# FFN set-up phase: double-buffered PSUM for the row sums and low-rank projections, an unrolled TensorE loop, and work moved from VectorE to GpSimd

A Trainium2 kernel in raw Bass, reviewed for correctness before it was run.

## The reference

~~~python
import numpy as np
import jax
import jax.numpy as jnp
def _softmax(x, axis=-1):
    return jax.nn.softmax(x, axis=axis)
def _gelu(x):
    return jax.nn.gelu(x, approximate=True)
def _silu(x):
    return jax.nn.silu(x)
def _sigmoid(x):
    return jax.nn.sigmoid(x)
def _layernorm(x, axis=-1, eps=1e-05):
    m = jnp.mean(x, axis=axis, keepdims=True)
    v = jnp.var(x, axis=axis, keepdims=True)
    return (x - m) / jnp.sqrt(v + eps)
def _scatter_add(tgt, idx, src, axis=0):
    return tgt.at[idx].add(src)
def _segment_sum(src, seg, n):
    return jax.ops.segment_sum(src, seg, n)
kernel_name = 'mk_recurrent_d1_jaxref_r8_95ae8a'
def setup_inputs(seed: int=0):
    np.random.seed(seed)
    _w = jnp.asarray
    def _L0_attn_setup():
        import jax, jax.numpy as jnp
        import numpy as np
        D_MODEL, N_HEADS, LATENT, ROPE = (512, 128, 64, 64)
        HEAD_DIM = D_MODEL // N_HEADS
        B, S = (2, 128)
        key = jax.random.key(seed)
        ks = jax.random.split(key, 9)
        def w(k, i, o):
            return jax.random.normal(k, (i, o), dtype=jnp.float32) * (1.0 / np.sqrt(i))
        return {'x': jax.random.normal(ks[0], (B, S, D_MODEL), dtype=jnp.float32), 'Wq_down': w(ks[1], D_MODEL, LATENT), 'Wq_up': w(ks[2], LATENT, N_HEADS * HEAD_DIM), 'Wq_rope': w(ks[3], D_MODEL, N_HEADS * ROPE), 'Wkv_down': w(ks[4], D_MODEL, LATENT), 'Wk_up': w(ks[5], LATENT, N_HEADS * HEAD_DIM), 'Wv_up': w(ks[6], LATENT, N_HEADS * HEAD_DIM), 'Wk_rope': w(ks[7], D_MODEL, ROPE), 'Wo': w(ks[8], N_HEADS * HEAD_DIM, D_MODEL)}
    _L0_attn_in = _L0_attn_setup()
    def _L0_ffn_setup():
        import jax, jax.numpy as jnp
        import numpy as np
        LORA_SCALING = 1.0 / 2.0
        def _qlora_linear(x, wq, A, B):
            w = jnp.tile(wq, (1, 4))
            base = x @ w.T
            lora = x @ A.T @ B.T
            return base + lora * LORA_SCALING
        key = jax.random.key(seed)
        ks = jax.random.split(key, 10)
        d, h, r = (512, 1376, 2)
        return {'x': jax.random.normal(ks[0], (16, 1, d), dtype=jnp.float32), 'w1q': jax.random.normal(ks[1], (h, d // 4), dtype=jnp.float32) * 0.02, 'a1': jax.random.normal(ks[2], (r, d), dtype=jnp.float32) * 0.02, 'b1': jax.random.normal(ks[3], (h, r), dtype=jnp.float32) * 0.02, 'w3q': jax.random.normal(ks[4], (h, d // 4), dtype=jnp.float32) * 0.02, 'a3': jax.random.normal(ks[5], (r, d), dtype=jnp.float32) * 0.02, 'b3': jax.random.normal(ks[6], (h, r), dtype=jnp.float32) * 0.02, 'w2q': jax.random.normal(ks[7], (d, h // 4), dtype=jnp.float32) * 0.02, 'a2': jax.random.normal(ks[8], (r, h), dtype=jnp.float32) * 0.02, 'b2': jax.random.normal(ks[9], (d, r), dtype=jnp.float32) * 0.02}
    _L0_ffn_in = _L0_ffn_setup()
    _d = {'L0_attn_x': _L0_attn_in['x'], 'L0_attn_Wq_down': _L0_attn_in['Wq_down'], 'L0_attn_Wq_up': _L0_attn_in['Wq_up'], 'L0_attn_Wq_rope': _L0_attn_in['Wq_rope'], 'L0_attn_Wkv_down': _L0_attn_in['Wkv_down'], 'L0_attn_Wk_up': _L0_attn_in['Wk_up'], 'L0_attn_Wv_up': _L0_attn_in['Wv_up'], 'L0_attn_Wk_rope': _L0_attn_in['Wk_rope'], 'L0_attn_Wo': _L0_attn_in['Wo'], 'L0_ffn_w1q': _L0_ffn_in['w1q'], 'L0_ffn_a1': _L0_ffn_in['a1'], 'L0_ffn_b1': _L0_ffn_in['b1'], 'L0_ffn_w3q': _L0_ffn_in['w3q'], 'L0_ffn_a3': _L0_ffn_in['a3'], 'L0_ffn_b3': _L0_ffn_in['b3'], 'L0_ffn_w2q': _L0_ffn_in['w2q'], 'L0_ffn_a2': _L0_ffn_in['a2'], 'L0_ffn_b2': _L0_ffn_in['b2']}
    _x0 = _d['L0_attn_x']
    _d['L0_attn_x'] = jax.random.normal(jax.random.fold_in(jax.random.key(seed), 1), (8, 256, 512), dtype=_x0.dtype)
    del _x0
    return _d
def reference(L0_attn_x, L0_attn_Wq_down, L0_attn_Wq_up, L0_attn_Wq_rope, L0_attn_Wkv_down, L0_attn_Wk_up, L0_attn_Wv_up, L0_attn_Wk_rope, L0_attn_Wo, L0_ffn_w1q, L0_ffn_a1, L0_ffn_b1, L0_ffn_w3q, L0_ffn_a3, L0_ffn_b3, L0_ffn_w2q, L0_ffn_a2, L0_ffn_b2):
    def _L0_attn_ref(x, Wq_down, Wq_up, Wq_rope, Wkv_down, Wk_up, Wv_up, Wk_rope, Wo):
        import jax, jax.numpy as jnp
        import numpy as np
        D_MODEL, N_HEADS, LATENT, ROPE = (512, 128, 64, 64)
        HEAD_DIM = D_MODEL // N_HEADS
        B, S = (2, 128)
        b, s, _ = x.shape
        c_q = x @ Wq_down
        c_kv = x @ Wkv_down
        q_c = (c_q @ Wq_up).reshape(b, s, N_HEADS, HEAD_DIM)
        q_r = (x @ Wq_rope).reshape(b, s, N_HEADS, ROPE)
        k_c = (c_kv @ Wk_up).reshape(b, s, N_HEADS, HEAD_DIM)
        v_c = (c_kv @ Wv_up).reshape(b, s, N_HEADS, HEAD_DIM)
        k_r = x @ Wk_rope
        scale = jnp.asarray((HEAD_DIM + ROPE) ** 0.5, x.dtype)
        scores = (jnp.einsum('bqhd,bkhd->bhqk', q_c, k_c) + jnp.einsum('bqhd,bkd->bhqk', q_r, k_r)) / scale
        attn = jax.nn.softmax(scores, axis=-1)
        out = jnp.einsum('bhqk,bkhd->bqhd', attn, v_c)
        out = out.reshape(b, s, N_HEADS * HEAD_DIM)
        return out @ Wo
    def _L0_ffn_ref(x, w1q, a1, b1, w3q, a3, b3, w2q, a2, b2):
        import jax, jax.numpy as jnp
        import numpy as np
        LORA_SCALING = 1.0 / 2.0
        def _qlora_linear(x, wq, A, B):
            w = jnp.tile(wq, (1, 4))
            base = x @ w.T
            lora = x @ A.T @ B.T
            return base + lora * LORA_SCALING
        gate = jax.nn.silu(_qlora_linear(x, w1q, a1, b1))
        up = _qlora_linear(x, w3q, a3, b3)
        return _qlora_linear(gate * up, w2q, a2, b2)
    x = L0_attn_x
    xn = _layernorm(x, axis=-1)
    s = _L0_attn_ref(xn, L0_attn_Wq_down, L0_attn_Wq_up, L0_attn_Wq_rope, L0_attn_Wkv_down, L0_attn_Wk_up, L0_attn_Wv_up, L0_attn_Wk_rope, L0_attn_Wo)
    g = _silu(_L0_ffn_ref(xn, L0_ffn_w1q, L0_ffn_a1, L0_ffn_b1, L0_ffn_w3q, L0_ffn_a3, L0_ffn_b3, L0_ffn_w2q, L0_ffn_a2, L0_ffn_b2))
    x = x + s * g
    return x
_drawn_inputs = setup_inputs
def setup_inputs(seed=0):
    import zlib
    import numpy as np
    out = dict(_drawn_inputs(seed))
    spreads = {}
    factors = {}
    for name, (base, spread) in spreads.items():
        noise = np.random.default_rng([zlib.crc32(name.encode()), seed]).standard_normal(out[name].shape)
        drawn = base * np.exp(spread * noise) if base else spread * noise
        out[name] = jnp.asarray(drawn.astype(out[name].dtype))
    for name, factor in factors.items():
        out[name] = (out[name] * factor).astype(out[name].dtype)
    return out
~~~

## The kernel before

This version passed the check below.

Parts that the change does not touch are left out, as marked.

~~~python
import concourse.bass as bass
from concourse import mybir
from contextlib import ExitStack
F32 = mybir.dt.float32
F32R = mybir.dt.float32r
ALU = mybir.AluOpType
ACT = mybir.ActivationFunctionType
AX = mybir.AxisListType
B, S, D = 8, 256, 512
T = B * S
H, HD, LAT, ROPE = 128, 4, 64, 64
KD = D // 128
GH = 16
G = H // GH
SH = 4
NS = GH // SH
NT = G * B
SCALE = float(HD + ROPE) ** -0.5
FF = 1376
RANK = 2
FB = FF // 4
FR = [128, 128, FB - 256]
CH = 512
NC = T // CH
EPS = 1e-5
def hold(eng, passed, semaphore, value):
    eng.wait_ge(semaphore, value)
    eng.sem_inc(passed, 1)
def wait(eng, semaphore, value):
    if not (isinstance(value, int) and value <= 0):
        eng.wait_ge(semaphore, value)
# ... lines 32 to 35 left out
def over_chunks_more(eng, body):
# ... lines 37 to 39 left out
    body(NC - 1, False)
def load_attention(sp, o_dram, num, den, c, nd_loaded):
    for kt in range(KD):
        for n, dst in enumerate((num, den)):
            sp.dma_start(dst[:, kt, :],
                         o_dram[2 * kt:2 * kt + 2, :, bass.ds(c * CH, CH)]
                         .rearrange("g (j r) n -> (g j) r n", j=SH)[:, 16 * n:16 * n + 16, :]).then_inc(nd_loaded, 16)
def attn_ffn_layer(nc, x, wq_down, wq_up, wq_rope, wkv_down, wk_up, wv_up, wk_rope, wo,
                   w1qT, a1T, b1T, w3qT, a3T, b3T, w2qT, a2T, b2T, out):
    v_dram = nc.dram_tensor("v_scratch", [T, H * HD], F32, kind="Internal").ap()
    o_dram = nc.dram_tensor("o_scratch", [G, 128, T], F32, kind="Internal").ap()
# ... lines 51 to 53 left out
    with top:
        def sb(ctx, name, shape, dt=F32):
            return ctx.enter_context(nc.sbuf_tensor(name, shape, dt))
        def sem(name):
            return top.enter_context(nc.semaphore(name))
# ... lines 59 to 83 left out
def project_inputs(nc, sb, sem, passed, x_tok, wq_down, wkv_down, wk_rope, wv_up, wq_up, wk_up, v_dram,
                   xh, xl, cT, krh, krlh, up_all, ident, w_stage, wh, wl, wq_rope, w_staged, w_hi, w_ready,
                   vs, v_stored):
    NTL = CH // 128
    ctx = ExitStack()
    with ctx:
# ... lines 90 to 101 left out
        tp = [ctx.enter_context(nc.psum_tensor(f"tp{i}", [128, 512], F32)) for i in range(2)]
        cp = ctx.enter_context(nc.psum_tensor("cp", [128, CH], F32))
        kp = ctx.enter_context(nc.psum_tensor("kp", [128, CH], F32))
        vp = [ctx.enter_context(nc.psum_tensor(f"vp{i}", [128, 512], F32)) for i in range(2)]
# ... lines 106 to 133 left out
        def _(sp):
# ... lines 135 to 140 left out
            for c in range(1, NC):
                sp.dma_start(x_in[:, c * NTL:(c + 1) * NTL, :],
                             x_tok[:, c * NTL:(c + 1) * NTL, :]).then_inc(x_loaded[c], 16)
            sp.wait_ge(zeroed, 2)
            sp.dma_start(up_all[0:64, :, 0:64], wq_up.rearrange("p (g n) -> p g n", g=G)).then_inc(up_loaded, 16)
            sp.dma_start(up_all[64:128, :, 64:128], wk_up.rearrange("p (g n) -> p g n", g=G)).then_inc(up_loaded, 16)
# ... lines 147 to 155 left out
        def _(pool):
            nc.gpsimd.memset(ident[:, :], 0.0).then_inc(zeroed, 1)
            nc.gpsimd.memset(up_all[:, :, :], 0.0).then_inc(zeroed, 1)
            pool.wait_ge(zeroed, 2)
            nc.gpsimd.affine_select(out=ident[:, :], in_=ident[:, :], compare_op=ALU.not_equal, fill=1.0,
                                    base=0, pattern=[[-1, 128]], channel_multiplier=1).then_inc(ident_ready, 1)
            pool.wait_ge(ident_ready, 1)
            pool.wait_ge(ws_hi, 1)
            nc.gpsimd.tensor_tensor(wsl[:, :, :], ws[:, :, :], wsh[:, :, :], ALU.subtract).then_inc(ws_ready, 1)
            for s in range(NS):
                pool.wait_ge(w_staged[s], 16)
                nc.gpsimd.tensor_copy(wh[:, s], w_stage[:, s]).then_inc(w_hi, 1)
                pool.wait_ge(w_hi, s + 1)
                nc.gpsimd.tensor_tensor(wl[:, s], w_stage[:, s], wh[:, s], ALU.subtract).then_inc(w_ready, 1)
        @block.scalar
        def _(act):
            def hi_transposed(c, i):
                act.wait_ge(transposed, c * NTL + i + 1)
                nc.scalar.activation(xh[:, :, bass.ds(c * CH + i * 128, 128)],
                                     tp[i % 2][:, :].rearrange("p (k n) -> p k n", k=KD),
                                     ACT.Copy).then_inc(xh_done, 1)
            def body(c, more):
                act.wait_ge(c_done, c + 1)
                wait(act, v_done, c * NTL)
                nc.scalar.activation(cc[:, :], cp[:, :], ACT.Copy).then_inc(cc_ready, 1)
                act.wait_ge(kr_done, c + 1)
                nc.scalar.activation(krh[:, bass.ds(c * CH, CH)], kp[:, :], ACT.Copy).then_inc(krh_done, 1)
                nc.scalar.activation(krlh[64:128, bass.ds(c * CH, CH)], kp[64:128, :], ACT.Copy).then_inc(krl_done, 1)
                act.wait_ge(cc_ready, c + 1)
                nc.scalar.activation(cT[:, bass.ds(c * CH, CH)], cc[:, :], ACT.Copy)
                for i in range(NTL):
# ... lines 187 to 190 left out
                    if i == 0:
                        wait(act, v_stored, 16 * c)
                    nc.scalar.activation(vs[:, i, :], vp[i % 2][:, :], ACT.Copy).then_inc(vs_ready, 1)
            act.wait_ge(var_ready, 1)
            nc.scalar.activation(std[:, 0:NTL], var[:, 0:NTL], ACT.Sqrt).then_inc(std_ready, 1)
            act.wait_ge(small_loaded, 80)
            nc.scalar.activation(wsh[:, :, :], ws[:, :, :], ACT.Copy).then_inc(ws_hi, 1)
            for i in range(NTL):
                hi_transposed(0, i)
# ... lines 200 to 203 left out
        def _(dve):
# ... lines 205 to 227 left out
            def normalise(c):
                wait(dve, transposed, c * NTL)
                for i in range(NTL):
                    n = c * NTL + i
                    nc.vector.tensor_scalar(xn[:, i, :], x_in[:, bass.ds(n, 1), :].rearrange("p a d -> p (a d)"),
                                            mv[:, bass.ds(n, 1), 0:1].rearrange("p a o -> p (a o)"),
                                            rs[:, 3, bass.ds(n, 1)], ALU.subtract, ALU.mult).then_inc(xn_ready, 1)
            def lo_transposed(c, i):
                dve.wait_ge(xh_done, c * NTL + i + 1)
                xs = bass.ds(c * CH + i * 128, 128)
                nc.vector.tensor_tensor(xl[:, :, xs], tp[i % 2][:, :].rearrange("p (k n) -> p k n", k=KD),
                                        xh[:, :, xs], ALU.subtract).then_inc(xl_done, 1)
            def body(c, more):
                if more:
                    normalise(c + 1)
                dve.wait_ge(krh_done, c + 1)
                nc.vector.tensor_tensor(krlh[0:64, bass.ds(c * CH, CH)], kp[0:64, :],
                                        krh[0:64, bass.ds(c * CH, CH)], ALU.subtract).then_inc(krl_done, 1)
                if more:
                    for i in range(NTL):
# ... lines 248 to 255 left out
        def _(pe):
            pe.wait_ge(ident_ready, 1)
            pe.wait_ge(small_loaded, 80)
            def transpose(c, i):
                pe.wait_ge(xn_ready, c * NTL + i + 1)
                if i < 2:
                    wait(pe, xl_done, c * NTL)
                else:
                    pe.wait_ge(xl_done, c * NTL + i - 1)
# ... lines 265 to 268 left out
            def body(c, more):
                pe.wait_ge(xl_done, (c + 1) * NTL)
                pe.wait_ge(ws_ready, 1)
                xs = bass.ds(c * CH, CH)
                wait(pe, cc_ready, c)
                for dst, lo, done in ((cp, 0, c_done), (kp, 128, kr_done)):
                    if lo:
                        wait(pe, krl_done, 2 * c)
                    for k in range(KD):
                        for n, (w, xx) in enumerate(((wsh, xh), (wsh, xl), (wsl, xh))):
# ... lines 279 to 282 left out
                for i in range(NTL):
# ... lines 284 to 286 left out
                    if i < 2:
                        wait(pe, vs_ready, c * NTL)
                    else:
                        pe.wait_ge(vs_ready, c * NTL + i - 1)
# ... lines 291 to 295 left out
def attention(nc, sb, sem, passed, xh, xl, cT, krh, krlh, w_stage, wh, wl, wq_rope, w_staged, w_hi, w_ready,
              up_all, ident, v_dram, o_dram, v_stored):
    KC = 64 + 3 * HD * SH
    ctx = ExitStack()
    with ctx:
# ... lines 301 to 312 left out
        st = ctx.enter_context(nc.psum_tensor("st", [128, 2, SH, S], F32))
        sx = ctx.enter_context(nc.psum_tensor("sx", [128, 2, 512], F32))
        pj = ctx.enter_context(nc.psum_tensor("pj", [128, 2, S], F32))
        ob = ctx.enter_context(nc.psum_tensor("ob", [128, 2, S], F32))
# ... lines 317 to 350 left out
        def _(sp):
# ... lines 352 to 374 left out
            def body(t, first, stage):
                for s in range(NS):
# ... lines 377 to 389 left out
                    if stage is not None:
                        hold(sp, passed, w_ready, stage * NS + s + 1)
                        sp.dma_start(w_stage[:, s], wq_rope[bass.ds(stage + 1, 1), s].rearrange("a p (k n) -> (a p) k n", k=KD)).then_inc(w_staged[s], 16)
            sp.sem_inc(o_stored, 16)
            sp.wait_ge(init_done, 6)
            for zeroed in slot_zeroed:
                sp.wait_ge(zeroed, 1)
            sp.wait_ge(v_stored, 16 * NC)
            load_v(0, 0)
            load_content(0, 0)
# ... lines 400 to 422 left out
        def _(pool):
            def copy_up(g):
                nc.gpsimd.tensor_copy(up[:, :], up_all[:, bass.ds(g, 1), :].rearrange("p a n -> p (a n)")).then_inc(up_ready, 1)
            copy_up(0)
            nc.gpsimd.memset(slot1[:, 2:4, :, :].bitcast(F32), 0.0).then_inc(slot_zeroed[1], 1)
# ... lines 428 to 432 left out
            def refill(g, s):
                hold(pool, passed, w_hi, g * NS + s + 1)
                nc.gpsimd.tensor_tensor(wl[:, s], w_stage[:, s], wh[:, s], ALU.subtract).then_inc(w_ready, 1)
            def body(t, b, first, refill_g):
                if refill_g is not None:
# ... lines 438 to 490 left out
        def _(act):
            def content_hi(tt):
                act.wait_ge(content_done, tt + 1)
                nc.scalar.activation(content[64:128, 1, :], ob[64:128, 1, :], ACT.Copy)
                nc.scalar.activation(content[:, 0, :], ob[:, 1, :], ACT.Copy).then_inc(ct_hi, 1)
            def body(t, first, last, more, refill_g):
                for s in range(NS if not last else 3):
                    u = t * NS + s
                    has_v = not first or s >= 3
                    if s == NS - 1 and not first:
                        act.wait_ge(av_done, t * NS)
                        act.wait_ge(o_stored, 16 * t)
                        nc.scalar.activation(o_sb[:, :], ob[:, 0, :], ACT.Copy).then_inc(o_evac, 1)
                    for kt in range(2):
                        if has_v:
                            v = u - 3
                            act.wait_ge(st_done, 2 * v + kt + 1)
                            if kt == 0 and not (first and s == 3):
                                act.wait_ge(av_done, v)
                            nc.scalar.activation(probs[:, kt], st[:, kt], ACT.Exp, scale=SCALE).then_inc(exp_done, 1)
                        if s == NS - 1 and kt == 0 and more:
                            for n in range(NS):
                                act.wait_ge(ct_in[n], 80 * (t + 1))
                            content_hi(t + 1)
                    if not last:
# ... lines 516 to 518 left out
                        for e in range(2):
                            nc.scalar.activation(slot1[0:64, s, e:SH:2, :], pj[64 * e:64 * e + 64, :, :],
                                                 ACT.Copy).then_inc(qh_done, 1)
                    if refill_g is not None:
                        act.wait_ge(w_staged[s], 16 * (refill_g + 1))
                        nc.scalar.activation(wh[:, s], w_stage[:, s], ACT.Copy).then_inc(w_hi, 1)
            content_hi(0)
            act.wait_ge(init_done, 6)
            for zeroed in slot_zeroed:
                act.wait_ge(zeroed, 1)
            body(0, True, False, True, None)
            with act.Fori(1, B - 1) as b:
# ... lines 531 to 541 left out
            act.wait_ge(o_stored, 16 * NT)
            nc.scalar.activation(o_sb[:, :], ob[:, 0, :], ACT.Copy).then_inc(o_evac, 1)
        @block.vector
        def _(dve):
            def content_lo(tt):
                dve.wait_ge(ct_hi, tt + 1)
                for lo, piece in ((0, 1), (64, 2)):
                    nc.vector.tensor_tensor(content[lo:lo + 64, piece, :], ob[lo:lo + 64, 1, :],
                                            content[lo:lo + 64, 0, :], ALU.subtract).then_inc(ct_lo, 1)
            def body(t, first, last, more):
                for s in range(NS if not last else 2):
# ... lines 553 to 570 left out
                    if not last:
                        for e in range(2):
                            dve.wait_ge(qh_done, 2 * u + e + 1)
                            nc.vector.tensor_tensor(slot2[64:128, s, e:SH:2, :], pj[64 * e:64 * e + 64, :, :],
                                                    slot1[0:64, s, e:SH:2, :], ALU.subtract).then_inc(ql_done, 1)
            nc.vector.memset(slot1[:, 0:2, :, :].bitcast(F32), 0.0).then_inc(slot_zeroed[0], 1)
            content_lo(0)
            iterations(dve, body)
        @block.tensor
        def _(pe):
# ... lines 581 to 584 left out
            def transpose_max(s, v):
                pe.wait_ge(max_done, v * SH + SH)
                nc.tensor.transpose(sx[0:SH * 2, 0, 0:128], mx[:, s, :], ident[:, :]).then_inc(mt_done, 1)
            def scores(s, v, first, between=None):
                pe.wait_ge(ql_done, 2 * v + 2)
# ... lines 590 to 670 left out
            pe.wait_ge(init_done, 6)
            for zeroed in slot_zeroed:
                pe.wait_ge(zeroed, 1)
            pe.wait_ge(ct_lo, 2)
            iterations(pe, body)
def finish(nc, sb, sem, passed, x_tok, xh, xl, o_dram, wo, w1qT, a1T, b1T, w3qT, a3T, b3T, w2qT, a2T, b2T, out_tok):
    ctx = ExitStack()
    with ctx:
        NR = len(FR)
        w13h = sb(ctx, "w13h", [128, 2, FF], F32R)
        w13l = sb(ctx, "w13l", [128, 2, FF], F32R)
        w2h = sb(ctx, "w2h", [128, NR, D], F32R)
        w2l = sb(ctx, "w2l", [128, NR, D], F32R)
        woh = sb(ctx, "woh", [128, KD, D], F32R)
        wol = sb(ctx, "wol", [128, KD, D], F32R)
        b13 = sb(ctx, "b13", [96, 2, FF], F32R)
        lr = sb(ctx, "lr", [96, T], F32R)
        sh = sb(ctx, "sh", [128, T], F32R)
        sl = sb(ctx, "sl", [128, T], F32R)
        a2 = sb(ctx, "a2", [128, NR, 4, 32])
        b2 = sb(ctx, "b2", [128, D])
        num = sb(ctx, "num", [128, KD, CH])
        den = sb(ctx, "den", [128, KD, CH])
        nd_loaded = sem("nd_loaded")
        recip = sem("recip_done")
        setup_ffn(nc, sb, sem, passed, xh, xl, wo, w1qT, a1T, b1T, w3qT, a3T, b3T, w2qT, a2T, b2T,
                  w13h, w13l, w2h, w2l, woh, wol, b13, lr, sh, sl, a2, b2, o_dram, num, den, nd_loaded, recip)
        ffn_and_output(nc, sb, sem, passed, x_tok, xh, xl, o_dram, w13h, w13l, w2h, w2l, woh, wol, b13, lr, sh, sl,
                       a2, b2, num, den, nd_loaded, recip, out_tok)
def setup_ffn(nc, sb, sem, passed, xh, xl, wo, w1qT, a1T, b1T, w3qT, a3T, b3T, w2qT, a2T, b2T,
              w13h, w13l, w2h, w2l, woh, wol, b13, lr, sh, sl, a2, b2, o_dram, num, den, nd_loaded, recip):
    NR = len(FR)
    FH = FF // 2
    ctx = ExitStack()
    with ctx:
        raw13 = sb(ctx, "raw13", [128, 2, FF])
        raw2 = sb(ctx, "raw2", [128, NR, D])
        rawo = sb(ctx, "rawo", [128, KD, D])
        rawb = sb(ctx, "rawb", [96, 2, FH])
        rawa = sb(ctx, "rawa", [128, KD, 2 * RANK])
        la = sb(ctx, "la", [128, KD, 96])
        lah = sb(ctx, "lah", [128, KD, 96], F32R)
        lal = sb(ctx, "lal", [128, KD, 96], F32R)
        one = sb(ctx, "one", [128, 128])
        oner = sb(ctx, "oner", [128, 128], F32R)
        lrt = sb(ctx, "lrt", [96, CH], F32R)
        sp_ = ctx.enter_context(nc.psum_tensor("sump", [128, CH], F32))
        lp = ctx.enter_context(nc.psum_tensor("lp", [96, CH], F32))
        loaded = [sem(f"fl{i}") for i in range(5)]
        zeroed = sem("f_zeroed")
        pads = sem("f_pads")
        eye = sem("f_eye")
        la_ready = sem("f_la_ready")
        la_hi = sem("f_la_hi")
        la_split = sem("f_la_split")
        hi = sem("f_hi")
        lo = sem("f_lo")
        sum_done = sem("f_sum_done")
        lp_done = sem("f_lp_done")
        sh_done = sem("f_sh_done")
        sl_done = sem("f_sl_done")
        lrh_done = sem("f_lrh_done")
        lr_done = sem("f_lr_done")
        b_zero = sem("f_b_zero")
        b_hi = sem("f_b_hi")
        b_lo = sem("f_b_lo")
        block = ctx.enter_context(nc.Block())
        @block.sync
        def _(sp):
            sp.dma_start(rawa[:, :, 0:RANK], a1T.rearrange("(k p) n -> p k n", p=128)).then_inc(loaded[0], 16)
            sp.dma_start(rawa[:, :, RANK:2 * RANK], a3T.rearrange("(k p) n -> p k n", p=128)).then_inc(loaded[0], 16)
            sp.dma_start(raw13[:, 0, :], w1qT).then_inc(loaded[1], 16)
            sp.dma_start(raw13[:, 1, :], w3qT).then_inc(loaded[1], 16)
            sp.dma_start(raw2[:, 0:2, :], w2qT[0:256, :].rearrange("(k p) n -> p k n", p=128)).then_inc(loaded[2], 16)
            sp.dma_start(raw2[0:FR[2], 2, :], w2qT[256:FB, :]).then_inc(loaded[2], 16)
            sp.dma_start(rawo[:, :, :], wo.rearrange("(k p) n -> p k n", p=128)).then_inc(loaded[2], 16)
            load_attention(sp, o_dram, num, den, 0, nd_loaded)
            sp.wait_ge(b_zero, 1)
            for hf in range(2):
                wait(sp, b_lo, hf)
                for r in (0, 32, 64):
                    sp.dma_start(rawb[r:r + RANK, 0, :], b1T[:, hf * FH:(hf + 1) * FH]).then_inc(loaded[4], 16)
                    sp.dma_start(rawb[r + RANK:r + 2 * RANK, 1, :], b3T[:, hf * FH:(hf + 1) * FH]).then_inc(loaded[4], 16)
            sp.wait_ge(zeroed, 4)
            for r in range(NR):
                sp.dma_start(a2[0:FR[r], r, :, 0:RANK],
                             a2T.rearrange("(j p) n -> p j n", j=4)[128 * r:128 * r + FR[r], :, :]).then_inc(pads, 16)
            for j in range(4):
                sp.dma_start(b2[32 * j:32 * j + RANK, :], b2T).then_inc(pads, 16)
            sp.wait_ge(pads, 16 * 7)
        @block.gpsimd
        def _(pool):
            nc.gpsimd.memset(rawb[:, :, :], 0.0).then_inc(b_zero, 1)
            nc.gpsimd.memset(one[:, :], 0.0).then_inc(zeroed, 1)
            nc.gpsimd.memset(la[:, :, :], 0.0).then_inc(zeroed, 1)
            nc.gpsimd.memset(a2[:, :, :, :], 0.0).then_inc(zeroed, 1)
            nc.gpsimd.memset(b2[:, :], 0.0).then_inc(zeroed, 1)
            pool.wait_ge(zeroed, 4)
            nc.gpsimd.affine_select(out=one[:, :], in_=one[:, :], compare_op=ALU.not_equal, fill=1.0,
                                    base=0, pattern=[[-1, 128]], channel_multiplier=1).then_inc(eye, 1)
            pool.wait_ge(loaded[0], 32)
            for c in (0, 32, 64):
                nc.gpsimd.tensor_copy(la[:, :, c:c + 2 * RANK], rawa[:, :, :]).then_inc(la_ready, 1)
            pool.wait_ge(hi, 2)
            nc.gpsimd.tensor_tensor(w2l[:, 0:2, :], raw2[:, 0:2, :], w2h[:, 0:2, :], ALU.subtract)
            nc.gpsimd.tensor_tensor(w2l[0:FR[2], 2, :], raw2[0:FR[2], 2, :], w2h[0:FR[2], 2, :], ALU.subtract)
            nc.gpsimd.tensor_tensor(wol[:, :, :], rawo[:, :, :], woh[:, :, :], ALU.subtract).then_inc(lo, 1)
        @block.scalar
        def _(act):
            act.wait_ge(eye, 1)
            nc.scalar.activation(oner[:, :], one[:, :], ACT.Copy).then_inc(la_hi, 1)
            act.wait_ge(la_ready, 3)
            nc.scalar.activation(lah[:, :, :], la[:, :, :], ACT.Copy).then_inc(la_hi, 1)
            def b_hi_part(hf):
                act.wait_ge(loaded[4], 96 * (hf + 1))
                nc.scalar.activation(b13[:, :, hf * FH:(hf + 1) * FH], rawb[:, :, :], ACT.Copy).then_inc(b_hi, 1)
            act.wait_ge(loaded[1], 32)
            nc.scalar.activation(w13h[:, :, :], raw13[:, :, :], ACT.Copy).then_inc(hi, 1)
            def chunk(c):
                cs = bass.ds(c * CH, CH)
                act.wait_ge(sum_done, c + 1)
                nc.scalar.activation(sh[:, cs], sp_[:, :], ACT.Copy).then_inc(sh_done, 1)
                act.wait_ge(lp_done, c + 1)
                wait(act, lr_done, c)
                nc.scalar.activation(lr[0:64, cs], lp[0:64, :], ACT.Copy, scale=0.5)
                nc.scalar.activation(lrt[64:96, :], lp[64:96, :], ACT.Copy, scale=0.5).then_inc(lrh_done, 1)
            chunk(0)
            act.wait_ge(loaded[2], 48)
            nc.scalar.activation(w2h[:, 0:2, :], raw2[:, 0:2, :], ACT.Copy)
            nc.scalar.activation(w2h[0:FR[2], 2, :], raw2[0:FR[2], 2, :], ACT.Copy)
            nc.scalar.activation(woh[:, :, :], rawo[:, :, :], ACT.Copy).then_inc(hi, 1)
            chunk(1)
            b_hi_part(0)
            chunk(2)
            b_hi_part(1)
            chunk(3)
        @block.vector
        def _(dve):
            dve.wait_ge(la_hi, 2)
            nc.vector.tensor_tensor(lal[:, :, :], la[:, :, :], lah[:, :, :], ALU.subtract).then_inc(la_split, 1)
            dve.wait_ge(hi, 1)
            nc.vector.tensor_tensor(w13l[:, :, :], raw13[:, :, :], w13h[:, :, :], ALU.subtract).then_inc(lo, 1)
            def chunk(c):
                cs = bass.ds(c * CH, CH)
                dve.wait_ge(sh_done, c + 1)
                nc.vector.tensor_tensor(sl[:, cs], sp_[:, :], sh[:, cs], ALU.subtract).then_inc(sl_done, 1)
                dve.wait_ge(lrh_done, c + 1)
                nc.vector.scalar_tensor_tensor(out=lr[64:96, cs], in0=lp[64:96, :], scalar=0.5, in1=lrt[64:96, :],
                                               op0=ALU.mult, op1=ALU.subtract).then_inc(lr_done, 1)
            def b_lo_part(hf):
                dve.wait_ge(b_hi, hf + 1)
                fs = slice(hf * FH, (hf + 1) * FH)
                nc.vector.tensor_tensor(b13[32:64, :, fs], rawb[32:64, :, :], b13[32:64, :, fs],
                                        ALU.subtract).then_inc(b_lo, 1)
            def reciprocals(kts):
                for kt in kts:
                    nc.vector.reciprocal(den[:, kt, :], den[:, kt, :]).then_inc(recip, 1)
            chunk(0)
            dve.wait_ge(nd_loaded, 16 * 2 * KD)
            reciprocals((0,))
            chunk(1)
            reciprocals((1,))
            b_lo_part(0)
            chunk(2)
            reciprocals((2,))
            b_lo_part(1)
            chunk(3)
            reciprocals((3,))
        @block.tensor
        def _(pe):
            pe.wait_ge(la_hi, 1)
            def chunk(c, first=False):
                cs = bass.ds(c * CH, CH)
                wait(pe, sl_done, c)
                for k in range(KD):
                    for xx in (xh, xl):
                        last = nc.tensor.matmul(sp_[:, :], oner[:, :], xx[:, k, cs],
                                                start=(k == 0 and xx is xh), stop=(k == KD - 1 and xx is xl))
                last.then_inc(sum_done, 1)
                if first:
                    pe.wait_ge(la_hi, 2)
                    pe.wait_ge(la_split, 1)
                wait(pe, lr_done, c)
                for k in range(KD):
                    for n, (w, xx) in enumerate(((lah, xh), (lah, xl), (lal, xh))):
                        last = nc.tensor.matmul(lp[:, :], w[:, k, :], xx[:, k, cs],
                                                start=(k == 0 and n == 0), stop=(k == KD - 1 and n == 2))
                last.then_inc(lp_done, 1)
            chunk(0, True)
            with pe.Fori(1, NC) as c:
                chunk(c)
def ffn_and_output(nc, sb, sem, passed, x_tok, xh, xl, o_dram, w13h, w13l, w2h, w2l, woh, wol, b13, lr, sh, sl,
                   a2, b2, num, den, nd_loaded, recip, out_tok):
    NR = len(FR)
    NI = CH // 128
    MT = NR * 4
    ctx = ExitStack()
    with ctx:
        oh, ol = xh[:, :, 0:CH], xl[:, :, 0:CH]
        hh, hl = xh[:, 0:NR, CH:2 * CH], xl[:, 0:NR, CH:2 * CH]
        gate = sb(ctx, "gate", [128, 2, CH])
        hid = sb(ctx, "hid", [128, 2, 4, CH])
        hsum = sb(ctx, "hsum", [128, 2, CH])
        z = sb(ctx, "z", [128, CH])
        xt = sb(ctx, "xt", [128, 2, D])
        gt = sb(ctx, "gt", [128, 2, D])
        res = sb(ctx, "res", [128, 2, D])
        gp = [ctx.enter_context(nc.psum_tensor(f"gp{i}", [128, CH], F32)) for i in range(2)]
        up = [ctx.enter_context(nc.psum_tensor(f"up{i}", [128, CH], F32)) for i in range(2)]
        zp = ctx.enter_context(nc.psum_tensor("zp", [128, CH], F32))
        yp = [ctx.enter_context(nc.psum_tensor("yp", [128, D], F32)), zp]
        ap = [ctx.enter_context(nc.psum_tensor(f"ap{i}", [128, D], F32)) for i in range(2)]
        xt_loaded = [sem(f"xt_loaded{i}") for i in range(2)]
        on_done = sem("on_done")
        oh_done = sem("oh_done")
        ol_done = sem("ol_done")
        gate_done = sem("gate_done")
        up_done = sem("up_done")
        silu_done = sem("silu_done")
        hid_done = sem("hid_done")
        zmm_done = sem("zmm_done")
        hs_step = sem("hs_step")
        hh_done = sem("hh_done")
        hl_done = sem("hl_done")
        z_ready = sem("z_ready")
        y_done = sem("y_done")
        g_done = sem("g_done")
        a_done = sem("a_done")
        prod_done = sem("prod_done")
        res_done = sem("res_done")
        stored = [sem(f"stored{i}") for i in range(2)]
        block = ctx.enter_context(nc.Block())
        @block.sync
        def _(sp):
            def chunk(c, more):
                def load_xt(i):
                    sp.dma_start(xt[:, i % 2, :], x_tok[:, bass.ds(c * NI + i, 1), :]
                                 .rearrange("p a d -> p (a d)")).then_inc(xt_loaded[i % 2], 16)
                wait(sp, res_done, c * NI)
                load_xt(0)
                load_xt(1)
                if more:
                    hold(sp, passed, ol_done, (c + 1) * KD)
                    load_attention(sp, o_dram, num, den, c + 1, nd_loaded)
                for i in range(NI):
                    hold(sp, passed, res_done, c * NI + i + 1)
# ... lines 917 to 921 left out
            for i in range(2):
                sp.wait_ge(stored[i], 16 * NC * NI // 2)
        @block.gpsimd
        def _(pool):
            def normalise(c, kt):
                hold(pool, passed, recip, c * KD + kt + 1)
                nc.gpsimd.tensor_tensor(num[:, kt, :], num[:, kt, :], den[:, kt, :], ALU.mult).then_inc(on_done, 1)
            def chunk(c, more):
                for i in range(NI):
# ... lines 931 to 938 left out
        def hi_part(act, c, r):
            n = FR[r]
            act.wait_ge(hs_step, (c * NR + r) * 3 + 3)
            if r == 0:
                wait(act, y_done, c * NI)
            nc.scalar.activation(hh[0:n, r, :], hsum[0:n, 1, :], ACT.Copy).then_inc(hh_done, 1)
        @block.scalar
        def _(act):
            def chunk(c):
                for m in range(MT):
# ... lines 949 to 953 left out
                    else:
                        wait(act, hid_done, c * MT)
                    nc.scalar.activation(gate[0:n, m % 2, :], gp[m % 2][0:n, :], ACT.Silu).then_inc(silu_done, 1)
                    if 2 <= m < 2 + KD:
                        act.wait_ge(on_done, c * KD + m - 1)
                        if m == 2:
                            wait(act, a_done, c * NI)
                        nc.scalar.activation(oh[:, m - 2, :], num[:, m - 2, :], ACT.Copy).then_inc(oh_done, 1)
                    if m % 4 == 1 and m > 4:
                        hi_part(act, c, r - 1)
                hi_part(act, c, NR - 1)
                act.wait_ge(zmm_done, (c + 1) * NR)
                nc.scalar.activation(z[:, :], zp[:, :], ACT.Copy, scale=0.5).then_inc(z_ready, 1)
                for i in range(NI):
                    act.wait_ge(y_done, c * NI + i + 1)
                    if i >= 2:
                        act.wait_ge(prod_done, c * NI + i - 1)
                    else:
                        wait(act, prod_done, c * NI)
                    nc.scalar.activation(gt[:, i % 2, :], yp[i % 2][:, :], ACT.Silu).then_inc(g_done, 1)
            over_chunks(act, chunk)
        @block.vector
        def _(dve):
            def chunk(c, more):
                for m in range(MT):
# ... lines 979 to 982 left out
                    if j == 0:
                        wait(dve, zmm_done, c * NR + max(r - 1, 0))
                    nc.vector.tensor_tensor(hid[0:n, r % 2, j, :], up[m % 2][0:n, :], gate[0:n, m % 2, :],
                                            ALU.mult).then_inc(hid_done, 1)
                    if j >= 1:
# ... lines 988 to 991 left out
                        else:
                            wait(dve, hl_done, c * NR + r)
                        src = hid[0:n, r % 2, 0, :] if j == 1 else hsum[0:n, (j - 1) % 2, :]
                        nc.vector.tensor_tensor(hsum[0:n, j % 2, :], src, hid[0:n, r % 2, j, :], ALU.add).then_inc(hs_step, 1)
                    if j == 3:
                        dve.wait_ge(hh_done, c * NR + r + 1)
                        nc.vector.tensor_tensor(hl[0:n, r, :], hsum[0:n, 1, :], hh[0:n, r, :],
                                                ALU.subtract).then_inc(hl_done, 1)
                    if 3 <= m < 3 + KD:
                        dve.wait_ge(oh_done, c * KD + m - 2)
                        nc.vector.tensor_tensor(ol[:, m - 3, :], num[:, m - 3, :], oh[:, m - 3, :],
                                                ALU.subtract).then_inc(ol_done, 1)
                for i in range(NI):
                    if more:
                        if i == 0:
                            dve.wait_ge(nd_loaded, (c + 2) * 16 * 2 * KD)
                        nc.vector.reciprocal(den[:, i, :], den[:, i, :]).then_inc(recip, 1)
                    dve.wait_ge(g_done, c * NI + i + 1)
                    dve.wait_ge(a_done, c * NI + i + 1)
                    if i < 2:
                        wait(dve, stored[i % 2], 16 * (c * (NI // 2)))
                    else:
                        dve.wait_ge(stored[i % 2], 16 * (c * (NI // 2) + 1))
# ... lines 1015 to 1018 left out
        def _(pe):
            def chunk(c):
                cs = bass.ds(c * CH, CH)
                def low_rank(r):
                    n = FR[r]
                    pe.wait_ge(hid_done, c * MT + 4 * r + 4)
                    if r == 0:
                        wait(pe, g_done, c * NI)
                    for j in range(4):
                        last = nc.tensor.matmul(zp[32 * j:32 * j + 32, :], a2[0:n, r, j, :], hid[0:n, r % 2, j, :],
                                                start=(r == 0), stop=(r == NR - 1), tile_position=(0, 32 * j))
                    last.then_inc(zmm_done, 1)
                def attn_out(i):
                    if i >= 2:
                        pe.wait_ge(prod_done, c * NI + i - 1)
                    else:
                        wait(pe, prod_done, c * NI)
                    for k in range(KD):
                        for n, (o, w) in enumerate(((oh, woh), (oh, wol), (ol, woh))):
# ... lines 1038 to 1040 left out
                for m in range(MT):
# ... lines 1042 to 1044 left out
                    for w, (dst, done) in enumerate(((gp, gate_done), (up, up_done))):
                        if m >= 2:
                            pe.wait_ge(hid_done, c * MT + m - 1)
                        else:
                            wait(pe, hid_done, c * MT)
                        nc.tensor.matmul(dst[m % 2][0:n, :], w13h[:, w, lo:lo + n], sh[:, cs], start=True, stop=False)
                        nc.tensor.matmul(dst[m % 2][0:n, :], w13h[:, w, lo:lo + n], sl[:, cs], start=False, stop=False)
# ... lines 1052 to 1062 left out
                for i in range(NI):
# ... lines 1064 to 1066 left out
                    else:
                        wait(pe, g_done, c * NI)
                    for r in range(NR):
                        n = FR[r]
                        for q, (h, w) in enumerate(((hh, w2h), (hh, w2l), (hl, w2h))):
                            nc.tensor.matmul(yp[i % 2][:, :], h[0:n, r, ts], w[0:n, r, :],
                                             start=(r == 0 and q == 0), stop=False)
                    nc.tensor.matmul(yp[i % 2][:, :], z[:, ts], b2[:, :], start=False, stop=True).then_inc(y_done, 1)
                    if 1 <= i < NI - 1:
                        attn_out(i + 1)
            over_chunks(pe, chunk)
_INS = ["x", "Wq_down", "Wq_up", "Wq_rope", "Wkv_down", "Wk_up", "Wv_up", "Wk_rope", "Wo"]
_FFN = ["w1q", "a1", "b1", "w3q", "a3", "b3", "w2q", "a2", "b2"]
def kernel(**inputs):
# ... lines 1081 to 1086 left out
    def give(name, a):
        a = _np.ascontiguousarray(a)
        arrays[name] = a
        args[name] = nc.dram_tensor(name, a.shape, _mybir.dt.from_np(a.dtype), kind="ExternalInput").ap()
# ... lines 1091 to 1100 left out
    out = nc.dram_tensor("out_dram", shape, _mybir.dt.float32, kind="ExternalOutput").ap()
# ... lines 1102 to 1109 left out
~~~

## The change

The set-up phase of the FFN is meant to overlap better. The sums in `sump` and the LoRA projections each get two PSUM banks, so TensorE can start chunk c+1 while ScalarE and VectorE still evacuate chunk c; the TensorE loop is unrolled so that the bank can be picked by parity. The low parts of `w13` and `b13` move from VectorE to GpSimd. GpSimd's zeroing is reordered behind separate semaphores so that the identity and the `la` matrix are ready first, and the first attention load is issued earlier.

~~~diff
--- before.py
+++ after.py
@@ -713,12 +713,14 @@
         lal = sb(ctx, "lal", [128, KD, 96], F32R)
         one = sb(ctx, "one", [128, 128])
         oner = sb(ctx, "oner", [128, 128], F32R)
         lrt = sb(ctx, "lrt", [96, CH], F32R)
-        sp_ = ctx.enter_context(nc.psum_tensor("sump", [128, CH], F32))
-        lp = ctx.enter_context(nc.psum_tensor("lp", [96, CH], F32))
+        sump = [ctx.enter_context(nc.psum_tensor(f"sump{i}", [128, CH], F32)) for i in range(2)]
+        lp = [ctx.enter_context(nc.psum_tensor(f"lp{i}", [96, CH], F32)) for i in range(2)]
         loaded = [sem(f"fl{i}") for i in range(5)]
         zeroed = sem("f_zeroed")
+        one_zero = sem("f_one_zero")
+        la_zero = sem("f_la_zero")
         pads = sem("f_pads")
         eye = sem("f_eye")
         la_ready = sem("f_la_ready")
         la_hi = sem("f_la_hi")
@@ -740,42 +742,52 @@
             sp.dma_start(rawa[:, :, 0:RANK], a1T.rearrange("(k p) n -> p k n", p=128)).then_inc(loaded[0], 16)
             sp.dma_start(rawa[:, :, RANK:2 * RANK], a3T.rearrange("(k p) n -> p k n", p=128)).then_inc(loaded[0], 16)
             sp.dma_start(raw13[:, 0, :], w1qT).then_inc(loaded[1], 16)
             sp.dma_start(raw13[:, 1, :], w3qT).then_inc(loaded[1], 16)
+            load_attention(sp, o_dram, num, den, 0, nd_loaded)
             sp.dma_start(raw2[:, 0:2, :], w2qT[0:256, :].rearrange("(k p) n -> p k n", p=128)).then_inc(loaded[2], 16)
             sp.dma_start(raw2[0:FR[2], 2, :], w2qT[256:FB, :]).then_inc(loaded[2], 16)
             sp.dma_start(rawo[:, :, :], wo.rearrange("(k p) n -> p k n", p=128)).then_inc(loaded[2], 16)
-            load_attention(sp, o_dram, num, den, 0, nd_loaded)
             sp.wait_ge(b_zero, 1)
             for hf in range(2):
                 wait(sp, b_lo, hf)
                 for r in (0, 32, 64):
                     sp.dma_start(rawb[r:r + RANK, 0, :], b1T[:, hf * FH:(hf + 1) * FH]).then_inc(loaded[4], 16)
                     sp.dma_start(rawb[r + RANK:r + 2 * RANK, 1, :], b3T[:, hf * FH:(hf + 1) * FH]).then_inc(loaded[4], 16)
-            sp.wait_ge(zeroed, 4)
+            sp.wait_ge(zeroed, 2)
             for r in range(NR):
                 sp.dma_start(a2[0:FR[r], r, :, 0:RANK],
                              a2T.rearrange("(j p) n -> p j n", j=4)[128 * r:128 * r + FR[r], :, :]).then_inc(pads, 16)
             for j in range(4):
                 sp.dma_start(b2[32 * j:32 * j + RANK, :], b2T).then_inc(pads, 16)
             sp.wait_ge(pads, 16 * 7)
         @block.gpsimd
         def _(pool):
-            nc.gpsimd.memset(rawb[:, :, :], 0.0).then_inc(b_zero, 1)
-            nc.gpsimd.memset(one[:, :], 0.0).then_inc(zeroed, 1)
-            nc.gpsimd.memset(la[:, :, :], 0.0).then_inc(zeroed, 1)
-            nc.gpsimd.memset(a2[:, :, :, :], 0.0).then_inc(zeroed, 1)
-            nc.gpsimd.memset(b2[:, :], 0.0).then_inc(zeroed, 1)
-            pool.wait_ge(zeroed, 4)
+            def b_lo_part(hf):
+                pool.wait_ge(b_hi, hf + 1)
+                fs = slice(hf * FH, (hf + 1) * FH)
+                nc.gpsimd.tensor_tensor(b13[32:64, :, fs], rawb[32:64, :, :], b13[32:64, :, fs],
+                                        ALU.subtract).then_inc(b_lo, 1)
+            nc.gpsimd.memset(one[:, :], 0.0).then_inc(one_zero, 1)
+            pool.wait_ge(one_zero, 1)
             nc.gpsimd.affine_select(out=one[:, :], in_=one[:, :], compare_op=ALU.not_equal, fill=1.0,
                                     base=0, pattern=[[-1, 128]], channel_multiplier=1).then_inc(eye, 1)
+            nc.gpsimd.memset(la[:, :, :], 0.0).then_inc(la_zero, 1)
+            pool.wait_ge(la_zero, 1)
             pool.wait_ge(loaded[0], 32)
             for c in (0, 32, 64):
                 nc.gpsimd.tensor_copy(la[:, :, c:c + 2 * RANK], rawa[:, :, :]).then_inc(la_ready, 1)
+            nc.gpsimd.memset(rawb[:, :, :], 0.0).then_inc(b_zero, 1)
+            nc.gpsimd.memset(a2[:, :, :, :], 0.0).then_inc(zeroed, 1)
+            nc.gpsimd.memset(b2[:, :], 0.0).then_inc(zeroed, 1)
+            pool.wait_ge(hi, 1)
+            nc.gpsimd.tensor_tensor(w13l[:, :, :], raw13[:, :, :], w13h[:, :, :], ALU.subtract).then_inc(lo, 1)
+            b_lo_part(0)
             pool.wait_ge(hi, 2)
             nc.gpsimd.tensor_tensor(w2l[:, 0:2, :], raw2[:, 0:2, :], w2h[:, 0:2, :], ALU.subtract)
             nc.gpsimd.tensor_tensor(w2l[0:FR[2], 2, :], raw2[0:FR[2], 2, :], w2h[0:FR[2], 2, :], ALU.subtract)
             nc.gpsimd.tensor_tensor(wol[:, :, :], rawo[:, :, :], woh[:, :, :], ALU.subtract).then_inc(lo, 1)
+            b_lo_part(1)
         @block.scalar
         def _(act):
             act.wait_ge(eye, 1)
             nc.scalar.activation(oner[:, :], one[:, :], ACT.Copy).then_inc(la_hi, 1)
@@ -786,15 +798,15 @@
                 nc.scalar.activation(b13[:, :, hf * FH:(hf + 1) * FH], rawb[:, :, :], ACT.Copy).then_inc(b_hi, 1)
             act.wait_ge(loaded[1], 32)
             nc.scalar.activation(w13h[:, :, :], raw13[:, :, :], ACT.Copy).then_inc(hi, 1)
             def chunk(c):
-                cs = bass.ds(c * CH, CH)
+                cs = slice(c * CH, (c + 1) * CH)
                 act.wait_ge(sum_done, c + 1)
-                nc.scalar.activation(sh[:, cs], sp_[:, :], ACT.Copy).then_inc(sh_done, 1)
+                nc.scalar.activation(sh[:, cs], sump[c % 2][:, :], ACT.Copy).then_inc(sh_done, 1)
                 act.wait_ge(lp_done, c + 1)
                 wait(act, lr_done, c)
-                nc.scalar.activation(lr[0:64, cs], lp[0:64, :], ACT.Copy, scale=0.5)
-                nc.scalar.activation(lrt[64:96, :], lp[64:96, :], ACT.Copy, scale=0.5).then_inc(lrh_done, 1)
+                nc.scalar.activation(lr[0:64, cs], lp[c % 2][0:64, :], ACT.Copy, scale=0.5)
+                nc.scalar.activation(lrt[64:96, :], lp[c % 2][64:96, :], ACT.Copy, scale=0.5).then_inc(lrh_done, 1)
             chunk(0)
             act.wait_ge(loaded[2], 48)
             nc.scalar.activation(w2h[:, 0:2, :], raw2[:, 0:2, :], ACT.Copy)
             nc.scalar.activation(w2h[0:FR[2], 2, :], raw2[0:FR[2], 2, :], ACT.Copy)
@@ -807,58 +819,49 @@
         @block.vector
         def _(dve):
             dve.wait_ge(la_hi, 2)
             nc.vector.tensor_tensor(lal[:, :, :], la[:, :, :], lah[:, :, :], ALU.subtract).then_inc(la_split, 1)
-            dve.wait_ge(hi, 1)
-            nc.vector.tensor_tensor(w13l[:, :, :], raw13[:, :, :], w13h[:, :, :], ALU.subtract).then_inc(lo, 1)
             def chunk(c):
-                cs = bass.ds(c * CH, CH)
+                cs = slice(c * CH, (c + 1) * CH)
                 dve.wait_ge(sh_done, c + 1)
-                nc.vector.tensor_tensor(sl[:, cs], sp_[:, :], sh[:, cs], ALU.subtract).then_inc(sl_done, 1)
+                nc.vector.tensor_tensor(sl[:, cs], sump[c % 2][:, :], sh[:, cs], ALU.subtract).then_inc(sl_done, 1)
                 dve.wait_ge(lrh_done, c + 1)
-                nc.vector.scalar_tensor_tensor(out=lr[64:96, cs], in0=lp[64:96, :], scalar=0.5, in1=lrt[64:96, :],
+                nc.vector.scalar_tensor_tensor(out=lr[64:96, cs], in0=lp[c % 2][64:96, :], scalar=0.5, in1=lrt[64:96, :],
                                                op0=ALU.mult, op1=ALU.subtract).then_inc(lr_done, 1)
-            def b_lo_part(hf):
-                dve.wait_ge(b_hi, hf + 1)
-                fs = slice(hf * FH, (hf + 1) * FH)
-                nc.vector.tensor_tensor(b13[32:64, :, fs], rawb[32:64, :, :], b13[32:64, :, fs],
-                                        ALU.subtract).then_inc(b_lo, 1)
             def reciprocals(kts):
                 for kt in kts:
                     nc.vector.reciprocal(den[:, kt, :], den[:, kt, :]).then_inc(recip, 1)
             chunk(0)
             dve.wait_ge(nd_loaded, 16 * 2 * KD)
             reciprocals((0,))
             chunk(1)
             reciprocals((1,))
-            b_lo_part(0)
             chunk(2)
             reciprocals((2,))
-            b_lo_part(1)
             chunk(3)
             reciprocals((3,))
         @block.tensor
         def _(pe):
             pe.wait_ge(la_hi, 1)
             def chunk(c, first=False):
-                cs = bass.ds(c * CH, CH)
-                wait(pe, sl_done, c)
+                cs = slice(c * CH, (c + 1) * CH)
+                wait(pe, sl_done, c - 1)
                 for k in range(KD):
                     for xx in (xh, xl):
-                        last = nc.tensor.matmul(sp_[:, :], oner[:, :], xx[:, k, cs],
+                        last = nc.tensor.matmul(sump[c % 2][:, :], oner[:, :], xx[:, k, cs],
                                                 start=(k == 0 and xx is xh), stop=(k == KD - 1 and xx is xl))
                 last.then_inc(sum_done, 1)
                 if first:
                     pe.wait_ge(la_hi, 2)
                     pe.wait_ge(la_split, 1)
-                wait(pe, lr_done, c)
+                wait(pe, lr_done, c - 1)
                 for k in range(KD):
                     for n, (w, xx) in enumerate(((lah, xh), (lah, xl), (lal, xh))):
-                        last = nc.tensor.matmul(lp[:, :], w[:, k, :], xx[:, k, cs],
+                        last = nc.tensor.matmul(lp[c % 2][:, :], w[:, k, :], xx[:, k, cs],
                                                 start=(k == 0 and n == 0), stop=(k == KD - 1 and n == 2))
                 last.then_inc(lp_done, 1)
             chunk(0, True)
-            with pe.Fori(1, NC) as c:
+            for c in range(1, NC):
                 chunk(c)
 def ffn_and_output(nc, sb, sem, passed, x_tok, xh, xl, o_dram, w13h, w13l, w2h, w2l, woh, wol, b13, lr, sh, sl,
                    a2, b2, num, den, nd_loaded, recip, out_tok):
     NR = len(FR)
~~~

## The check

The check is the build for the chip, then a run in the instruction-level simulator with its race detector on. The run must end, and the outputs must be finite and agree with the reference within bounds. The ways it can end:

A. it passes
B. a data race: two accesses to the same memory (SBUF, PSUM or DRAM) that nothing orders, a PSUM bank conflict among them
C. a semaphore race: a wait that different increments can meet, or an increment or clear that is not ordered with a wait and can change what the wait sees
D. deadlock or hang: instructions wait on each other for ever, whether the build finds the cycle, the simulator stops, or the run times out
E. NaN or inf turns up in an output or on the way
F. wrong values: finite, but they differ from the reference by more than the check allows
G. a read of memory that was never written or still holds another tile's data, or an access out of bounds
H. the build refuses the kernel: no space, an operand or instruction that the hardware rules do not allow, or a check of the builder such as low-precision accumulation
I. the chip stops the program with an error

## The review, before the run

The least trusted place is the new GpSimd stream. It now sits in the `rawb` hand-over between SP, ScalarE and itself, so a cycle or a lost edge would appear there. The PSUM parity waits come next.

**PSUM reuse on TensorE.** `sump[c % 2]` is guarded by `wait(pe, sl_done, c - 1)`.
- Chunks 0 and 1 skip the wait and use fresh banks. Chunk 2 waits for 1 and chunk 3 for 2.
- `sl_done` reaches c-1 when VectorE finishes chunk c-2, the last user of that bank.
- ScalarE's earlier read is covered, because VectorE waited on `sh_done` first.
- `lp[c % 2]` has the same shape with `lr_done`. VectorE's last read follows `lrh_done`, which follows both ScalarE reads of `lp` in queue order.
- While TensorE fills one parity, readers touch the other bank, so no bank is shared.
- Each tensor is 512 fp32 wide, one 2 KiB bank, so four banks are used. The next phase's eight banks are opened only after this context closes.

**`lrt`.** It stays single-buffered. ScalarE still has `wait(act, lr_done, c)` before rewriting it, so letting TensorE run ahead does not expose it.

**Split of `zeroed`.** `one` now has `one_zero` and `la` has `la_zero`, each waited on before the next GpSimd access. `zeroed` gets exactly two increments, `a2` and `b2`. SP's `sp.wait_ge(zeroed, 2)` matches and covers both before their DMAs. No other wait on `zeroed` remains.

**`rawb` hand-over.**
- The memset raises `b_zero`, and SP then loads half 0: six DMAs, 96.
- ScalarE waits for 96, writes `b13` and raises `b_hi`.
- GpSimd waits for `b_hi`, subtracts and raises `b_lo`. SP waits for `b_lo` 1 before loading half 1.
- ScalarE's read of `rawb` precedes `b_hi`, so the reload is ordered after both readers.
- The wait for 192 can only be met by the second six DMAs.
- ScalarE's second half of `b13` uses different columns from GpSimd's first half.

**Deadlock walk.**
- GpSimd reaches `wait_ge(hi, 1)` after `la_ready` 3, `b_zero` and `zeroed`. ScalarE's path to `hi` 1 needs only `eye`, `la_ready` and `loaded[1]`.
- `b_lo_part(0)` needs ScalarE to pass chunks 0 and 1. Those need TensorE and VectorE, which wait on nothing later in the GpSimd stream.
- `hi` 2 is raised before `b_hi` 1, so the following `wait_ge(hi, 2)` is already met.
- `b_hi` 2 needs half 1 loaded, which needs only `b_lo` 1. No cycle exists.
- SP blocks on `b_zero` only after issuing `rawa`, `raw13`, the attention load and `raw2`/`rawo`.

**Moved arithmetic.** `w13l` on GpSimd waits for `hi` 1 and for `raw13` through ScalarE's wait on `loaded[1]`. The fp32-minus-f32r-into-f32r form is already used on GpSimd for `wl`, `wsl` and `w2l`. All operands are in SBUF, as GpSimd requires. The in-place `b13[32:64]` subtract uses identical patterns for input and output, starting at partition 32.

**End of phase.** `lo` and the last `b_lo` are never waited on. The earlier version also left GpSimd's `w2l`/`wol` to the block end and passed, so that boundary orders GpSimd.

**Attention load.** Moving it earlier changes no destination. `num` and `den` belong to the outer scope, and eight DMAs still give 128 for `nd_loaded`.

**Uninitialised reads.** `rawb`, `la`, `a2` and `b2` are all still zeroed before partial loads.

**Indexing and resources.** `slice(c * CH, (c + 1) * CH)` equals the old range for integer c, and every caller now passes an integer. SBUF use is unchanged. The two new semaphores are small against the 256 on the core, of which some are reserved, though the full count lies in omitted lines.

**Numerics.** The formulas and the accumulation order are unchanged.

Chances: A 92%, B 2%, C 1%, D 1%, E 0.5%, F 1%, G 0.5%, H 1.5%, I 0.5%.

Forecast: A

## The result

The version failed with a data race.

~~~text
RaceCondition: Serialization hazard (Pool instruction with Q7 core 2 reading SBUF partitions 32-47 then Pool instruction with Q7 core 0 reading SBUF partitions 32-47): the earlier instruction is Pool instruction #710 and engine Pool is only synchronized with Pool instructions through #707 when the current instruction issues; two Q7 cores both reading, or both writing, the same 16 SBUF partitions at the same time can corrupt data and hang the Pool engine (seen on trn2 hardware). Make the Pool engine wait for the earlier instruction's completion before it issues the current one.
Earlier instruction:
I-4048 :  PL TensorTensor wait:S[f_hi]>=1 out=[dt.float32r@w13l_set:[[2752, 128], [1, 2752]]] in=[dt.float32@raw13_set:[[2752, 128], [1, 2752]], dt.float32r@w13h_set:[[2752, 128], [1, 2752]]] op=AluOpType.subtract  update:S[f_lo]++1
Current instruction:
I-4050 :  PL TensorTensor wait:S[f_b_hi]>=1 out=[dt.float32r@b13_set+88064:[[2752, 32], [1376, 2], [1, 688]]] in=[dt.float32@rawb_set+44032:[[1376, 32], [1, 1376]], dt.float32r@b13_set+88064:[[2752, 32], [1376, 2], [1, 688]]] op=AluOpType.subtract  update:S[f_b_lo]++1
~~~

## The repair

A later version passed the same check. Against the failing version:

~~~diff
--- before.py
+++ after.py
@@ -775,23 +775,26 @@
             pool.wait_ge(la_zero, 1)
             pool.wait_ge(loaded[0], 32)
             for c in (0, 32, 64):
                 nc.gpsimd.tensor_copy(la[:, :, c:c + 2 * RANK], rawa[:, :, :]).then_inc(la_ready, 1)
             nc.gpsimd.memset(rawb[:, :, :], 0.0).then_inc(b_zero, 1)
             nc.gpsimd.memset(a2[:, :, :, :], 0.0).then_inc(zeroed, 1)
             nc.gpsimd.memset(b2[:, :], 0.0).then_inc(zeroed, 1)
             pool.wait_ge(hi, 1)
             nc.gpsimd.tensor_tensor(w13l[:, :, :], raw13[:, :, :], w13h[:, :, :], ALU.subtract).then_inc(lo, 1)
+            pool.wait_ge(lo, 1)
             b_lo_part(0)
+            pool.wait_ge(b_lo, 1)
             pool.wait_ge(hi, 2)
             nc.gpsimd.tensor_tensor(w2l[:, 0:2, :], raw2[:, 0:2, :], w2h[:, 0:2, :], ALU.subtract)
             nc.gpsimd.tensor_tensor(w2l[0:FR[2], 2, :], raw2[0:FR[2], 2, :], w2h[0:FR[2], 2, :], ALU.subtract)
             nc.gpsimd.tensor_tensor(wol[:, :, :], rawo[:, :, :], woh[:, :, :], ALU.subtract).then_inc(lo, 1)
+            pool.wait_ge(lo, 2)
             b_lo_part(1)
         @block.scalar
         def _(act):
             act.wait_ge(eye, 1)
             nc.scalar.activation(oner[:, :], one[:, :], ACT.Copy).then_inc(la_hi, 1)
             act.wait_ge(la_ready, 3)
             nc.scalar.activation(lah[:, :, :], la[:, :, :], ACT.Copy).then_inc(la_hi, 1)
             def b_hi_part(hf):
                 act.wait_ge(loaded[4], 96 * (hf + 1))
~~~

## Which parts matter

Each of these was run through the same check:

- only the part of the repair at lines 784 to 785 (from `b_lo_part(0)`) of the failing version: failed with a data race, as before
- only the part of the repair at lines 789 to 789 (from `b_lo_part(1)`) of the failing version: failed with a data race, as before

## Why

The fault is in GpSimd's new instruction order:

`nc.gpsimd.tensor_tensor(w13l[:, :, :], raw13[:, :, :], w13h[:, :, :], ALU.subtract).then_inc(lo, 1)`
`b_lo_part(0)`

The first covers all 128 partitions. Inside `b_lo_part`, the subtract works on `b13[32:64, :, fs]` and `rawb[32:64, :, :]`, so it starts at partition 32. The message prints these offsets: 88064 = 32 × 2752 and 44032 = 32 × 1376.

By the message, Q7 core 2 reads partitions 32-47 in the first instruction and core 0 reads them in the second. This fits cores being dealt out from an operand's start partition, which is an inference from this message. Core 0 can finish its share of `w13l` and move on to partitions 32-47 while core 2 is still reading there. The two instructions touch different bytes, and no value passes between them. The hazard is two cores on one 16-partition group.

The only wait between them is `pool.wait_ge(b_hi, hf + 1)`, on a ScalarE increment. Its chain goes back through `loaded[4]` and SP to `b_zero`, which the `rawb` memset raises. It says nothing of `w13l`.

The message agrees: the earlier instruction is #710 and Pool is synchronised only through #707. Counting back from `w13l` over the `b2` and `a2` memsets gives the `rawb` memset as #707, if waits carry no number of their own.

The earlier version had this subtract on VectorE. The Pool instructions printed for this phase all started at partition 0, so on this reading each partition group stayed with one core.

By the same reading, the hazard arises at two more boundaries:
- `b_lo_part(0)` followed by `w2l[:, 0:2, :]`. The wait between is `pool.wait_ge(hi, 2)`, which ScalarE raises before `b_hi` 1, so it does not hold `w2l` back.
- `wol` followed by `b_lo_part(1)`, again separated only by a `b_hi` wait.

The repair puts a completion wait at each boundary:
- `pool.wait_ge(lo, 1)` holds `b_lo_part(0)` until `w13l` is done. In this version only the `w13l` and `wol` subtracts raise `lo`, so 1 can only mean `w13l`.
- `pool.wait_ge(b_lo, 1)` holds `w2l` until `b_lo_part(0)` is done.
- `pool.wait_ge(lo, 2)` holds `b_lo_part(1)` until `wol` is done. Each core takes its instructions in order, so both `w2l` subtracts are done too.

This is a cure: Pool now really waits for completion before the core-to-partition assignment shifts. The repair contains nothing else.

The runs of parts show that neither group suffices. With only the first two waits the check still fails with a data race, and so it does with only `pool.wait_ge(lo, 2)`. Their messages are not printed, so which pair each met is inferred. Whether the first two waits are each needed was not run separately; the reasoning above says they are.

The PSUM double-buffering, the unrolled TensorE loop, the split of `zeroed` and the earlier attention load are untouched by the repair and have no part in this.

## On a chip

Harm on a chip is possible by the tool message, which says that two Q7 cores both reading, or both writing, the same 16 partitions at once can corrupt data and hang the Pool engine, "seen on trn2 hardware". The Trainium skill's "GPSIMD Engine Reference" supports the missing order: consecutive Pool instructions are no barrier between the Q7 cores. It does not itself describe the read-against-read case, and no chip run of this kernel is shown.

## The review in hindsight

The review named the new GpSimd stream as least trusted, but examined it for deadlock, for data flow and for the form of its operands, not for order between the Q7 cores. It passed the decisive line with "The in-place `b13[32:64]` subtract uses identical patterns for input and output, starting at partition 32." That checked the instruction against itself. It assumed that consecutive Pool instructions on different tensors need no order between them.

It also wrote "`hi` 2 is raised before `b_hi` 1, so the following `wait_ge(hi, 2)` is already met". That is correct, and good news for a deadlock walk, but it also means that nothing separates `b_lo_part(0)` from `w2l`.

A list of the printed Pool instructions with their start partitions would have shown the odd one out: 0 everywhere, except 32 in the two `b_lo_part` calls. Beside it, each wait and the engine that raises it shows only ScalarE semaphores at those three boundaries.

That cores are dealt out from the start partition is first suggested by the core numbers in the tool message; the skill's GPSIMD page gives each core fixed partitions. The page's warning that Pool instructions do not order the cores was reason enough to ask the question. The PSUM parity, `rawb` hand-over and deadlock checks are not contradicted by any run.

## What to carry to other kernels

When work moves onto GpSimd, list its instructions in order with the start partition of each operand. Where the start partition changes, put a wait on the earlier Pool instruction's own completion semaphore, even if the two share no bytes. A wait on another engine's semaphore counts only if its chain runs back through the completion of that Pool instruction or of a later one. Check both sides of the odd instruction: here fixing only some of the boundaries still failed.
